# A change to a kernel

A Trainium2 kernel in raw Bass. Each change is traced through the code before it is run; then its result is given, and at the end why.

## The inputs

From the reference program:

~~~python
kernel_name = 'mk_vit_tower_postln_d1_tok_img1024_r4_00a3bc'
~~~

The reference program's inputs, by name, type and shape:

~~~text
x: float32 [64, 3, 96, 96]
L0_tok_W: float32 [256, 768]
L0_tok_b: float32 [256]
L0_tok_cls_token: float32 [1, 1, 256]
L0_tok_pos_embed: float32 [1, 37, 256]
L0_attn_Wq: float32 [256, 1024]
L0_attn_Wkv: float32 [256, 2048]
L0_attn_Wout: float32 [1024, 256]
L0_attn_b_out: float32 [256]
L0_attn_pos_emb: float32 [64, 64]
L0_ffn_router_w: float32 [256, 8]
L0_ffn_gate_w: float32 [8, 256, 256]
L0_ffn_up_w: float32 [8, 256, 256]
L0_ffn_down_w: float32 [8, 256, 256]
L0_ffn_shared_gate_w: float32 [256, 512]
L0_ffn_shared_up_w: float32 [256, 512]
L0_ffn_shared_down_w: float32 [512, 256]
~~~

## The kernel

This version passes the check below. Parts that the changes do not touch are left out, as marked.

~~~python
from contextlib import ExitStack
import concourse.bass as bass
from concourse import mybir
ALU = mybir.AluOpType
ACT = mybir.ActivationFunctionType
F32 = mybir.dt.float32
I16 = mybir.dt.int16
I32 = mybir.dt.int32
U32 = mybir.dt.uint32
AX_X = mybir.AxisListType.X
def vit_tower(nc, x, tok_w, tok_b, cls_token, pos_embed, wq, wkv, wout, b_out, cope_emb,
              router_w, gate_w, up_w, down_w, sh_gate_w, sh_up_w, sh_down_w, out):
    P = 128
    IMGS, CH, SIDE, _ = x.shape
    EMB, PD = tok_w.shape
    TOK = pos_embed.shape[1]
    PATCH = 16
    NPH = SIDE // PATCH
    KE = EMB // P
    KP = PD // P
    INNER = wq.shape[1]
    DH = cope_emb.shape[0]
    HEADS = INNER // DH
    FT = INNER // P
    NEXP, _, FF = gate_w.shape
    SH = sh_gate_w.shape[1] // FF
    TOPK = 2
    TPG = 3
    ROWS = TPG * TOK
    G = -(-IMGS // TPG)
    XR = TPG * CH * NPH
    NPAT = TPG * NPH * NPH
# ... lines 33 to 40 left out
    TOKENS = G * ROWS
    CAP = -(-G * ROWS // P) * P
    NT = (TOPK * G * ROWS - NEXP) // P + NEXP
# ... lines 44 to 46 left out
    with ExitStack() as ctx:
        def sb(name, shape, dt=F32):
            return ctx.enter_context(nc.sbuf_tensor(name, shape, dt))
        def sem(name):
            return ctx.enter_context(nc.semaphore(name))
        tokT = sb("tokT", [P, KP, EMB])
        wq_sb = sb("wq_sb", [P, KE, INNER])
        wkv_sb = sb("wkv_sb", [P, KE, 2 * INNER])
# ... lines 55 to 63 left out
        cope_nat = sb("cope_nat", [P, DH])
# ... lines 65 to 72 left out
        x_sb = sb("x_sb", [XR, PATCH * SIDE])
        xp_sb = sb("xp_sb", [XR, NPH, PATCH * PATCH])
        patT = sb("patT", [P, 2, NPH, XR])
        hT = sb("hT", [P, KE, TPG, TOK])
        htok = sb("htok", [P, EMB])
        qT = sb("qT", [P, FT, ROWS])
        qBD = sb("qBD", [P, FT, 2, ROWS])
        kT = sb("kT", [P, FT, ROWS])
# ... lines 81 to 116 left out
        topi = sb("topi", [P, 8], U32)
# ... lines 118 to 121 left out
        earlier = sb("earlier", [P, NEXP])
# ... lines 123 to 126 left out
        ids = sb("ids", [P, TOPK], U32)
        rec = sb("rec", [P, REC])
        slotu = sb("slotu", [P, TOPK], U32)
# ... lines 130 to 132 left out
        hidT = sb("hidT", [P, 2, KE, P])
# ... lines 134 to 136 left out
        no_ids = sb("no_ids", [P, SLOTS // P], U32)
        tile_no = sb("tile_no", [P, NT])
        past = sb("past", [P, NT, NEXP])
        cnt = sb("cnt", [P, 3, NEXP])
        tl = sb("tl", [P, 3, NT])
        tile_expert = sb("tile_expert", [P, NT], I32)
# ... lines 143 to 148 stand in the diff
        xg = attn[:].rearrange("p h b j -> p (h b j)")[:, :4 * EMB].rearrange("p (b e) -> p b e", b=4)
        NB = 4
        last_a = wkv_sb[:].rearrange("p k n -> p (k n)")
# ... lines 152 to 154 left out
        recc = wq_sb[:].rearrange("p k n -> p (k n)")[:, :NB * REC].rearrange("p (b e) -> p b e", b=NB)
# ... lines 156 to 161 left out
        ids_d = nc.dram_tensor("ids_d", [SLOTS, 1], U32, kind="Internal").ap()
        y_d = nc.dram_tensor("y_d", [TOPK * TOKENS, EMB], F32, kind="Internal").ap()
        ps_g = ctx.enter_context(nc.psum_tensor("ps_g", [P, 2, 512], F32))
        ps_t = ctx.enter_context(nc.psum_tensor("ps_t", [P, 2, 512], F32))
        ps_e = ctx.enter_context(nc.psum_tensor("ps_e", [P, 2, 512], F32))
        ps_s = ctx.enter_context(nc.psum_tensor("ps_s", [P, 512], F32))
        ps_acc = ctx.enter_context(nc.psum_tensor("ps_acc", [P, 512], F32))
        w_tok = sem("w_tok")
        w_q = sem("w_q")
        w_kv = sem("w_kv")
# ... lines 172 to 184 left out
        hT_ready = sem("hT_ready")
        qk_done = sem("qk_done")
        qk_sb = sem("qk_sb")
# ... lines 188 to 193 left out
        v_ready = sem("v_ready")
        ht_done = sem("ht_done")
        ht_sb = sem("ht_sb")
# ... lines 197 to 206 left out
        res1_done = sem("res1_done")
# ... lines 208 to 217 left out
        hid_ready = sem("hid_ready")
        hidt_done = sem("hidt_done")
        hidt_sb = sem("hidt_sb")
# ... lines 221 to 223 left out
        sum_read = sem("sum_read")
        rec_ready = sem("rec_ready")
        h1_stored = sem("h1_stored")
        rec_stored = sem("rec_stored")
        ids_stored = sem("ids_stored")
        ids_zeroed = sem("ids_zeroed")
# ... lines 230 to 235 stand in the diff
        tile_xt = sem("tile_xt")
        tile_xt_sb = sem("tile_xt_sb")
        tile_gu = sem("tile_gu")
# ... lines 239 to 244 left out
        tile_stored = [sem(f"tile_stored_{i}") for i in range(4)]
# ... lines 246 to 260 left out
        NFF = SH
        N_CONSTS = 17
        def first(g):
            return isinstance(g, int) and g == 0
# ... lines 265 to 270 left out
        def apart(eng):
            eng.nop(nofuse=True)
        block = ctx.enter_context(nc.Block())
        @block.sync
        def _(sp):
            def load_x(g, row):
                if not first(g):
                    sp.wait_ge(xp_ready, g)
                sp.dma_start(x_sb[:, :], x_rows[bass.ds(row, XR), :]).then_inc(x_in, 16)
            def store_rows(g, row):
                sp.wait_ge(h1_ready, g + 1)
                for j in range(TOPK):
                    sp.dma_start(h1_d[bass.ds(row + j * TOKENS, ROWS), :], h1[:ROWS]).then_inc(h1_stored, 16)
                sp.wait_ge(rec_ready, g + 1)
                sp.dma_start(rec_d[bass.ds(row, ROWS), :], rec[:ROWS]).then_inc(rec_stored, 16)
# ... lines 286 to 290 left out
            for h in range(2):
                sp.dma_start(cope_nat[DH * h:DH * h + DH, :], cope_emb).then_inc(w_small, 16)
            sp.dma_start(wq_sb[:, :, :], wq.rearrange("(t p) n -> p t n", p=P)).then_inc(w_q, 16)
            sp.dma_start(wkv_sb[:, :, :], wkv.rearrange("(t p) n -> p t n", p=P)).then_inc(w_kv, 16)
# ... lines 295 to 297 left out
            for t in range(KE):
                rows = slice(P * t, P * t + P)
                for j, w in enumerate((sh_gate_w, sh_up_w)):
                    sp.dma_start(sgu_sb[:, :, t, j, :], w[rows, :].rearrange("p (s f) -> p s f", f=FF)
                                 ).then_inc(w_ffn, 16)
                for j, w in enumerate((gate_w, up_w)):
# ... lines 304 to 310 left out
            load_x(1, XR)
            with sp.Fori(2, G - 1) as t:
                load_x(t, t * XR)
                store_rows(t - 2, (t - 2) * ROWS)
            load_x(G - 1, (IMGS - TPG) * CH * NPH)
            for g in range(G - 3, G):
                store_rows(g, g * ROWS)
            def load_ids(t, b):
                slot = nc.sync.value_load(tile_slot[0:1, bass.ds(t, 1)], min_val=0, max_val=SLOTS - P)
                sp.dma_start(ids_in[:, b:b + 1], ids_d[bass.ds(slot, P), :]).then_inc(tile_ids[b], 16)
# ... lines 321 to 332 left out
            def load_rec(g, row, b):
                sp.dma_start(recc[:ROWS, b], rec_d[bass.ds(row, ROWS), :]).then_inc(rec_in[b], 16)
                for j in range(TOPK):
                    sp.dma_start(yc[:ROWS, b, j], y_d[bass.ds(row + j * TOKENS, ROWS), :]).then_inc(rec_in[b], 16)
            def store(g, row, b, lo):
                sp.wait_ge(out_ready, g + 1)
                n = (ROWS - lo) // 16 * 16
                sp.dma_start(out_rows[bass.ds(row, n), :], outc[lo:lo + n, b]).then_inc(stored[b], 16)
# ... lines 341 to 343 left out
            for b in range(4):
                sp.wait_ge(tile_stored[b], 16 * -(-(NT - b) // 4))
            for g in range(NB):
                load_rec(g, g * ROWS, g)
            with sp.Fori(0, (G - 2) // NB - 1) as four:
                for b in range(NB):
                    g = four * NB + b
# ... lines 351 to 364 left out
        def _(pool):
            for buf in (qBD, cope_bd, gate):
# ... lines 367 to 377 left out
            for table, pattern, row in ((slot0, [[CAP, NEXP]], 0), (tile_no, [[1, NT]], 0), (idf, [[0, 1]], 1)):
# ... lines 379 to 392 left out
            def regroup(g):
                pool.wait_ge(x_in, g * 16 + 16)
                if not first(g):
                    pool.wait_ge(xt_done, g * 2)
                apart(pool)
                nc.gpsimd.tensor_copy(xp_sb[:, :, :].rearrange("p r (i w) -> p r i w", w=PATCH),
                                      x_sb[:, :].rearrange("p (i r w) -> p r i w", r=NPH, w=PATCH)
                                      ).then_inc(xp_ready, 1)
            def stage1(g):
                pool.wait_ge(ht_sb, g + 1)
                if first(g):
# ... lines 404 to 408 left out
            def scatter(f):
                pool.wait_ge(rec_ready, f + 1)
                apart(pool)
                for j in range(TOPK):
                    nc.gpsimd.indirect_dma_start(
                        ids_d[:, :], bass.IndirectOffsetOnAxis(ap=slotu[:ROWS, j:j + 1], axis=0),
# ... lines 415 to 419 left out
            with pool.Fori(1, G - 1) as t:
# ... lines 421 to 426 left out
            scatter(G - 2)
            norm(G - 1, var1, ve1, rs1, rstd1)
            scatter(G - 1)
# ... lines 430 to 437 stand in the diff
                apart(pool)
# ... lines 439 to 464 stand in the diff
                                        ).then_inc(rstd2, 1)
            with pool.Fori(0, G) as t:
# ... lines 467 to 481 stand in the diff
                pt = patT[:, :, :, :].rearrange("p h c (b k r) -> p h c b k r", b=TPG, k=CH)
                for m in range(KE):
                    for k in range(KP):
# ... lines 485 to 503 stand in the diff
                    for i in range(HB):
                        h = HB * s + i
                        mm = nc.tensor.matmul(banks[:ROWS, i // 4, i % 4 * ROWS:(i % 4 + 1) * ROWS],
                                              qBD[:, h // 2, h % 2], kT[:, h // 2], start=True, stop=True)
                    mm.then_inc(sim_done, 1)
            def cope_and_v(g):
                for f in range(FT):
                    c = f % 4 * 2 * SLP
                    mm = nc.tensor.matmul(ps_e[:ROWS, f // 4, c:c + 2 * SLP], qT[:, f], cope_bd[:, :, :],
                                          start=True, stop=True)
                mm.then_inc(cope_done, 1)
                for s, bank in enumerate([ps_g[:, 0], ps_g[:, 1]]):
                    for k in range(KE):
                        mm = nc.tensor.matmul(bank[:ROWS], hT[:, k],
                                              wkv_sb[:, k, INNER + 512 * s:INNER + 512 * s + 512],
                                              start=(k == 0), stop=(k == KE - 1))
                    mm.then_inc(v_done, 1)
                for k in range(KE):
                    mm = nc.tensor.transpose(ps_t[:ROWS, 1, k * P:(k + 1) * P],
                                             hT[:, k].rearrange("p b t -> p (b t)"), ident[:])
                mm.then_inc(ht_done, 1)
            def attend(g, ahead):
                if ahead is not None:
                    pe.wait_ge(sim_sb, ahead * 2 + 2)
                pe.wait_ge(attn_ready, g + 1)
                for s in range(4):
                    bank = (ps_g[:, s] if s < 2 else ps_t[:, s - 2])
                    for i in range(4):
                        mm = nc.tensor.transpose(bank[:ROWS, i * ROWS:(i + 1) * ROWS], attn[:ROWS, 4 * s + i],
                                                 ident[:ROWS, :ROWS])
                    mm.then_inc(at_done, 1)
                pe.wait_ge(v_ready, g * 2 + 2)
                for odd in range(2):
                    for h in range(odd, HEADS, 2):
# ... lines 538 to 540 left out
                        mm = nc.tensor.matmul(ps_e[odd * DH:odd * DH + DH, f // 4, f % 4 * ROWS:(f % 4 + 1) * ROWS],
                                              v_sb[:ROWS, h * DH:h * DH + DH], attnT[:ROWS, h],
# ... lines 543 to 545 left out
                if first(g):
                    pe.wait_ge(w_o, 32)
                for f in range(FT):
                    if f % 4 == 0:
                        pe.wait_ge(ot_sb, g * 2 + f // 4 + 1)
# ... lines 551 to 560 stand in the diff
                mm.then_inc(h1t_done, 1)
                pe.wait_ge(h1t_sb, f + 1)
                for k in range(KE):
# ... lines 564 to 571 stand in the diff
                                              start=(k == 0), stop=(k == KE - 1))
# ... lines 573 to 586 stand in the diff
                    for k in range(KE):
# ... lines 588 to 593 stand in the diff
                nc.tensor.matmul(ps_s[:ROWS, EMB:EMB + NEXP], ones[:ROWS, :ROWS], earlier[:ROWS],
                                 start=False, stop=True).then_inc(rank_done, 1)
            pe.wait_ge(w_tok, 16)
            pe.wait_ge(consts, N_CONSTS)
            for s, bank in enumerate([ps_g[:, 0], ps_g[:, 1], ps_t[:, 0]]):
                for j in range(2):
                    for m in range(KE):
                        mm = nc.tensor.transpose(bank[:, j * EMB + m * P:j * EMB + m * P + P],
# ... lines 602 to 604 left out
            for m in range(KE):
                mm = nc.tensor.transpose(ps_t[:, 1, m * (TOK + 2):(m + 1) * (TOK + 2)],
                                         pe_nat[:, m * P:(m + 1) * P], ident[:TOK + 2, :TOK + 2])
            mm.then_inc(setup_t, 1)
# ... lines 609 to 627 stand in the diff
            x_banks = [ps_s, ps_acc]
            def transpose_x(t, turn, b):
                pe.wait_ge(tile_x[b], turn * 16 + 16)
                for k in range(KE):
                    mm = nc.tensor.transpose(x_banks[b % 2][:, k * P:(k + 1) * P], xg[:, b, k * P:(k + 1) * P],
                                             ident[:])
                mm.then_inc(tile_xt, 1)
            def expert(t):
                return nc.tensor.value_load(tile_expert[0:1, bass.ds(t, 1)], min_val=0, max_val=NEXP - 1)
            def gate_up_tile(t, i, e):
                pe.wait_ge(tile_xt_sb, t + 1)
                for k in range(KE):
                    mm = nc.tensor.matmul(ps_g[:, i], xgT[:, i, k],
# ... lines 641 to 658 stand in the diff
                                          down_sb[:, bass.ds(e, 1), k].rearrange("p o f -> p (o f)"),
                                          start=(k == 0), stop=(k == KE - 1))
# ... lines 661 to 690 stand in the diff
                    if not first(g):
                        act.wait_ge(logits, g)
                    nc.scalar.copy(split(simS, 0, TOK)[:, 2 * s:2 * s + 2],
                                   banks[:ROWS, :, :4 * ROWS].rearrange("p k (h r) -> p k h r", h=4)[:, :, :, :TOK]
                                   ).then_inc(sim_first, 1)
            def score_tanh(g):
                act.wait_ge(sim_sb, g * 2 + 2)
                nc.scalar.activation(th[:ROWS], simS[:ROWS], ACT.Tanh, scale=0.5 * SCALE).then_inc(tanh_sb, 1)
            def v_and_h(g):
                for s, bank in enumerate([ps_g[:, 0], ps_g[:, 1]]):
                    act.wait_ge(v_done, g * 2 + s + 1)
                    nc.scalar.copy(v_sb[:ROWS, 512 * s:512 * s + 512], bank[:ROWS]).then_inc(v_ready, 1)
                act.wait_ge(ht_done, g + 1)
                if not first(g):
                    act.wait_ge(res1_done, g)
                nc.scalar.copy(htok[:ROWS], ps_t[:ROWS, 1, :EMB]).then_inc(ht_sb, 1)
            def attend(g):
                for s in range(2):
                    act.wait_ge(o_done, g * 2 + s + 1)
                    nc.scalar.copy(oT[:, 4 * s:4 * s + 4],
                                   ps_e[:, s, :4 * ROWS].rearrange("p (f r) -> p f r", f=4)).then_inc(ot_sb, 1)
            def softmax_exp(g):
                act.wait_ge(logits, g + 1)
                nc.scalar.activation(ex[:ROWS], lg[:ROWS], ACT.Exp).then_inc(exp_ready, 1)
            def spread(g):
# ... lines 716 to 722 stand in the diff
                def gate_tanh(i):
                    act.wait_ge(gu_done, f * NFF + i + 1)
                    nc.scalar.activation(thg[:ROWS, i % 2], ps_g[:ROWS, (i + 1) % 2, :FF], ACT.Tanh, scale=0.5
                                         ).then_inc(thg_ready, 1)
                gate_tanh(0)
                act.wait_ge(rlg_ready, f + 1)
# ... lines 729 to 762 stand in the diff
                nc.scalar.copy(xgT[:, i], x_banks[i][:, :EMB].rearrange("p (k r) -> p k r", k=KE)
                               ).then_inc(tile_xt_sb, 1)
# ... lines 765 to 785 stand in the diff
                def __init__(self, sem, per):
                    self.sem, self.per, self.n = sem, per, 0
                def did(self, ins):
# ... lines 789 to 799 left out
            def embed(g):
                dve.wait_ge(emb_done, g + 1)
                for m in range(KE):
                    src = ps_t[:, 0, m * NPAT:(m + 1) * NPAT].rearrange("p (c b r) -> p c b r", c=NPH, b=TPG)
                    dst = hT[:, m, :, 1:].rearrange("p b (r c) -> p c b r", c=NPH)
                    pos = posb[:, m, 1:].rearrange("p (r c) -> p c r", c=NPH).unsqueeze(2).to_broadcast(
                        [P, NPH, TPG, NPH])
                    V.tensor_tensor(dst, src, pos, ALU.add).then_inc(hT_ready, 1)
# ... lines 808 to 810 left out
            def scores(g):
                for s, banks in enumerate([ps_g, ps_t]):
                    dve.wait_ge(sim_first, g * 2 + s + 1)
                    src = banks[:ROWS, :, :4 * ROWS].rearrange("p k (h r) -> p k h r", h=4)
                    dst = split(simS, 0, TOK)[:, 2 * s:2 * s + 2]
                    for b in range(1, TPG):
                        apart(dve)
                        own = own_img[:ROWS, b:b + 1].unsqueeze(2).unsqueeze(3).to_broadcast([ROWS, 2, 4, TOK])
                        ins = V.copy_predicated(dst, own, src[:, :, :, b * TOK:(b + 1) * TOK])
                        if b < TPG - 1:
                            A.did(ins)
                            A.settle(g)
                        else:
                            ins.then_inc(sim_sb, 1)
            def cope(g, part):
                if part == 0:
                    dve.wait_ge(tanh_sb, g + 1)
                    A.did(V.tensor_scalar(gate[:ROWS, :, 1:1 + TOK], th[:ROWS], -0.5, 0.5, ALU.mult, ALU.add))
                if part == 1:
# ... lines 830 to 832 left out
                if part == 2:
# ... lines 834 to 839 left out
                if part == 3:
                    A.settle(g)
                    A.did(V.tensor_scalar(flat(dE), flat(dI), 62, None, ALU.bitwise_and))
                    for n, d in enumerate(SHIFTS):
# ... lines 844 to 848 left out
                if part == 4:
                    dve.wait_ge(cope_done, g + 1)
                    for n, d in enumerate(SHIFTS):
                        A.settle(g)
                        apart(dve)
                        A.did(V.copy_predicated(table[:, :, :, 0:SL - d], halves(bit[:, n], 0, SL - d),
                                                table[:, :, :, d:SL]))
                if part == 5:
# ... lines 857 to 860 left out
                    apart(dve)
                    A.did(V.copy_predicated(halves(nb, 0, TOK), halves(qpos, 0, TOK), table[:, :, :, 2:2 + TOK]))
                    A.did(V.tensor_scalar(flat(q).bitcast(U32), flat(q).bitcast(U32), 0x7FFFFFFF, None,
                                          ALU.bitwise_and))
                if part == 6:
# ... lines 866 to 881 left out
            def attention(g):
                keep = same_img[:ROWS].rearrange("p b j -> p (b j)").unsqueeze(1).to_broadcast([ROWS, 4, ROWS])
                for s in range(4):
                    bank = (ps_g[:, s] if s < 2 else ps_t[:, s - 2])
                    dve.wait_ge(at_done, g * 4 + s + 1)
                    V.tensor_tensor(attnT[:ROWS, 4 * s:4 * s + 4],
                                    bank[:ROWS, :4 * ROWS].rearrange("p (h r) -> p h r", h=4), keep, ALU.mult
                                    ).then_inc(at_sb, 1)
            def softmax_norm(g):
                dve.wait_ge(exp_ready, g + 1)
                S.did(V.tensor_reduce(den[:ROWS], ex[:ROWS], AX_X, ALU.add))
                S.settle(g)
                S.did(V.reciprocal(rden[:ROWS], den[:ROWS]))
                S.settle(g)
                V.tensor_tensor(lg[:ROWS], ex[:ROWS], rden[:ROWS].unsqueeze(2).to_broadcast([ROWS, HEADS, TOK]),
                                ALU.mult).then_inc(weights, 1)
            def norm1(g):
                dve.wait_ge(proj_done, g + 1)
                dve.wait_ge(htok_ready, g + 1)
                V.tensor_tensor(res1[:ROWS], ps_s[:ROWS, :EMB], htok[:ROWS], ALU.add).then_inc(res1_done, 1)
                dve.wait_ge(res1_done, g + 1)
                S.did(V.bn_stats(st1[:ROWS], res1[:ROWS]))
                S.settle(g)
                apart(dve)
                S.did(V.bn_aggr(mv1[:ROWS], st1[:ROWS]))
                S.settle(g)
                V.tensor_scalar(ve1[:ROWS], mv1[:ROWS, 1:2], EPS, None, ALU.add).then_inc(var1, 1)
                if not first(g):
                    dve.wait_ge(h1_stored, g * 16 * TOPK)
                    dve.wait_ge(h1t_done, g)
                dve.wait_ge(rstd1, g + 1)
                V.tensor_scalar(h1[:ROWS], res1[:ROWS], mv1[:ROWS, 0:1], rs1[:ROWS], ALU.subtract, ALU.mult
                                ).then_inc(h1_ready, 1)
                S.end()
            def router(f, part):
                if part == 0:
                    dve.wait_ge(rout_done, f + 1)
                    F.did(V.tensor_reduce(rmax[:ROWS], ps_s[:ROWS, :NEXP], AX_X, ALU.max))
                    F.settle(f)
                    V.tensor_scalar(rlg[:ROWS], ps_s[:ROWS, :NEXP], rmax[:ROWS], None, ALU.subtract
                                    ).then_inc(rlg_ready, 1)
                if part == 1:
# ... lines 924 to 928 left out
                    apart(dve)
                    F.did(V.max(top[:ROWS], rsc[:ROWS]))
                    F.settle(f)
                    apart(dve)
# ... lines 933 to 940 left out
            def hidden_sum(f):
                if not first(f):
# ... lines 943 to 945 left out
                V.tensor_tensor(rec[:ROWS, :EMB], ps_acc[:ROWS, :EMB], h1[:ROWS], ALU.add).then_inc(sum_read, 1)
                F.did(V.tensor_copy(rec[:ROWS, EMB:EMB + TOPK], top[:ROWS, :TOPK]))
            def slots(f):
                dve.wait_ge(rank_done, f + 1)
                F.did(V.tensor_tensor(slot8[:ROWS], ps_s[:ROWS, EMB:EMB + NEXP], slot0[:ROWS], ALU.add))
# ... lines 951 to 962 left out
            def hidden(f, i):
                bank = ps_g[:ROWS, (i + 1) % 2]
                dve.wait_ge(thg_ready, f * NFF + i + 1)
                F.did(V.scalar_tensor_tensor(sg[:ROWS, i % 2], thg[:ROWS, i % 2], 1.0, bank[:, :FF],
                                             ALU.add, ALU.mult))
                F.settle(f)
# ... lines 969 to 984 stand in the diff
            V.tensor_copy(posT[:], ps_t[:, 1, :KE * (TOK + 2)].rearrange("p (m t) -> p m t", m=KE)
                          ).then_inc(tables, 1)
            dve.wait_ge(tables, 1)
            for m in range(KE):
                V.tensor_scalar(posb[:, m, 1:], posT[:, m, 1:TOK], posT[:, m, TOK:TOK + 1], None, ALU.add
                                ).then_inc(tables, 1)
                V.tensor_tensor(hT[:, m, :, 0:1], posT[:, m, 0:1].unsqueeze(1).to_broadcast([P, TPG, 1]),
                                posT[:, m, TOK + 1:].unsqueeze(1).to_broadcast([P, TPG, 1]), ALU.add
                                ).then_inc(tables, 1)
            for h in range(2):
                part = slice(DH * h, DH * h + DH)
                V.tensor_copy(cope_bd[part, h, :SL], cope_nat[part, SL - 1::-1]).then_inc(tables, 1)
            dve.wait_ge(consts, N_CONSTS)
            V.tensor_copy(own_img[:], same_img[:, :, 0]).then_inc(tables, 1)
# ... lines 999 to 1020 stand in the diff
            ffn(G - 1, None)
            W = Steps(dve_tab, 0)
            dve.wait_ge(counted, 1)
            tiles_of, through, one8 = cnt[:, 0], cnt[:, 1], cnt[:, 2]
            W.did(V.tensor_scalar(tiles_of, ps_s[:, EMB:EMB + NEXP], (P - 1) / 2, 1.0 / P, ALU.add, ALU.mult))
# ... lines 1026 to 1031 left out
            by_tile = [P, NT, NEXP]
# ... lines 1033 to 1051 left out
            def hidden_tile(t, i):
                dve.wait_ge(tile_tanh, t + 1)
                V.scalar_tensor_tensor(sg[:, i], thg[:, i], 1.0, ps_g[:, i, :FF], ALU.add, ALU.mult
                                       ).then_inc(dve_tile, 1)
                dve.wait_ge(dve_tile, t + 1)
                V.scalar_tensor_tensor(hid[:, i], sg[:, i], 0.5, ps_g[:, i, FF:], ALU.mult, ALU.mult
                                       ).then_inc(tile_hid, 1)
            def y_tile(t, turn, b):
                if turn is not None:
                    dve.wait_ge(tile_stored[(b + 2) % 4], turn * 16)
# ... lines 1062 to 1067 left out
            with dve.Fori(1, NT // 4) as four:
                for b in range(4):
                    hidden_tile(four * 4 + b + 1, (b + 1) % 2)
                    y_tile(four * 4 + b, four + b // 2, b)
            hidden_tile(NT - 1, 1)
            y_tile(NT - 2, NT // 4, 0)
            y_tile(NT - 1, NT // 4, 1)
            L = Steps(dve_last, 4)
            def add_experts(turn, b):
                g = turn * NB + b
                dve.wait_ge(rec_in[b], (turn + 1) * 16 * (1 + TOPK))
# ... lines 1079 to 1085 left out
                apart(dve)
                L.did(V.bn_stats(stc[:ROWS, b], res))
                L.settle(g)
                apart(dve)
                L.did(V.bn_aggr(mvc[:ROWS, b], stc[:ROWS, b]))
                L.settle(g)
                V.tensor_scalar(vec[:ROWS, bass.ds(g, 1)], mvc[:ROWS, b, 1:2], EPS, None, ALU.add).then_inc(var2, 1)
                L.end()
            def norm2(turn, b):
                g = turn * NB + b
                if not first(turn):
                    dve.wait_ge(stored[b], turn * 32)
                dve.wait_ge(rstd2, g + 1)
                V.tensor_scalar(outc[:ROWS, b], resc[:ROWS, b], mvc[:ROWS, b, 0:1], rsc2[:ROWS, bass.ds(g, 1)],
# ... lines 1100 to 1133 left out
~~~

## The check

Each version is built for the chip and then run in the instruction-level simulator with its race detector on. The run must end, and the outputs must be finite and agree with the reference within bounds. A version can fail by a data race, a semaphore race, a deadlock, NaN or inf, wrong values, a read of memory that it has not written, or a refusal by the build. The simulator fills memory that was never written with NaN and refuses most reads of bytes that still belong to an earlier tile.

## Change 1, to the kernel above

~~~diff
--- before.py
+++ after.py
@@ -143,6 +143,7 @@
         tile_slot = sb("tile_slot", [P, NT], I32)
         ids_in = sb("ids_in", [P, 4], U32)
         ids_t = sb("ids_t", [P, 4], U32)
+        ids_y = sb("ids_y", [P, 4], U32)
         spare = attnT[:].rearrange("p h r -> p (h r)")
         xgT = spare[:, :4 * P].rearrange("p (i k r) -> p i k r", i=2, k=KE)
         y_sb = spare[:, 4 * P:4 * P + 2 * EMB].rearrange("p (i e) -> p i e", i=2)
@@ -230,6 +231,7 @@
         counted = sem("counted")
         tiles_ready = sem("tiles_ready")
         ids_taken = sem("ids_taken")
+        ids_kept = sem("ids_kept")
         xg_zeroed = sem("xg_zeroed")
         tile_ids = [sem(f"tile_ids_{i}") for i in range(4)]
         tile_x = [sem(f"tile_x_{i}") for i in range(4)]
@@ -430,8 +432,6 @@
             LAST_ID = TOPK * TOKENS - 1
             def gather_x(t, turn, b):
                 pool.wait_ge(tile_ids[b], turn * 16 + 16)
-                if not first(turn):
-                    pool.wait_ge(tile_stored[b], turn * 16)
                 apart(pool)
                 nc.gpsimd.tensor_copy(ids_t[:, b:b + 1], ids_in[:, b:b + 1]).then_inc(ids_taken, 1)
                 pool.wait_ge(ids_taken, t + 1)
@@ -439,26 +439,41 @@
                 nc.gpsimd.indirect_dma_start(xg[:, b], None, h1_d[:, :],
                                              bass.IndirectOffsetOnAxis(ap=ids_t[:, b:b + 1], axis=0),
                                              bounds_check=LAST_ID, oob_is_err=False).then_inc(tile_x[b], 16)
+            def keep_ids(t, turn, b):
+                pool.wait_ge(tile_x[b], turn * 16 + 16)
+                if not first(turn):
+                    pool.wait_ge(tile_stored[b], turn * 16)
+                apart(pool)
+                nc.gpsimd.tensor_copy(ids_y[:, b:b + 1], ids_t[:, b:b + 1]).then_inc(ids_kept, 1)
+                pool.wait_ge(ids_kept, t + 1)
             def scatter_y(t, b):
                 pool.wait_ge(tile_y_sb, t + 1)
                 apart(pool)
-                nc.gpsimd.indirect_dma_start(y_d[:, :], bass.IndirectOffsetOnAxis(ap=ids_t[:, b:b + 1], axis=0),
+                nc.gpsimd.indirect_dma_start(y_d[:, :], bass.IndirectOffsetOnAxis(ap=ids_y[:, b:b + 1], axis=0),
                                              y_sb[:, b % 2], None, bounds_check=LAST_ID, oob_is_err=False
                                              ).then_inc(tile_stored[b], 16)
             pool.wait_ge(h1_stored, 16 * TOPK * G)
             nc.gpsimd.memset(xg[:], 0.0).then_inc(xg_zeroed, 1)
             pool.wait_ge(xg_zeroed, 1)
-            gather_x(0, 0, 0)
-            gather_x(1, 0, 1)
+            for t in range(4):
+                gather_x(t, 0, t)
             for b in range(4):
-                gather_x(b + 2, (b + 2) // 4, (b + 2) % 4)
+                keep_ids(b, 0, b)
+                pool.wait_ge(tile_xt, b + 1)
+                gather_x(b + 4, 1, b)
                 scatter_y(b, b)
-            with pool.Fori(1, NT // 4) as four:
+            with pool.Fori(1, NT // 4 - 1) as four:
                 for b in range(4):
-                    gather_x(four * 4 + b + 2, four + (b + 2) // 4, (b + 2) % 4)
+                    keep_ids(four * 4 + b, four, b)
+                    pool.wait_ge(tile_xt, four * 4 + b + 1)
+                    gather_x(four * 4 + b + 4, four + 1, b)
                     scatter_y(four * 4 + b, b)
-            scatter_y(NT - 2, 0)
-            scatter_y(NT - 1, 1)
+            for t in range(NT - 6, NT):
+                keep_ids(t, t // 4, t % 4)
+                if t + 4 < NT:
+                    pool.wait_ge(tile_xt, t + 1)
+                    gather_x(t + 4, t // 4 + 1, t % 4)
+                scatter_y(t, t % 4)
             def norm_last(g):
                 pool.wait_ge(var2, g + 1)
                 nc.gpsimd.tensor_tensor(rsc2[:ROWS, bass.ds(g, 1)], vec[:ROWS, bass.ds(g, 1)], neg_half[:ROWS], ALU.pow
@@ -467,15 +482,15 @@
                 norm_last(t)
         @block.tensor
         def _(pe):
-            def project(g):
-                if not first(g):
-                    pe.wait_ge(v_ready, g * 2)
-                    pe.wait_ge(ht_sb, g)
+            def embed(g):
+                if not isinstance(g, int) or g > 1:
+                    pe.wait_ge(res1_done, g - 1)
+                    pe.wait_ge(sum_read, g - 1)
                 pe.wait_ge(xp_ready, g + 1)
                 apart(pe)
-                for half in range(2):
+                for half, bank in enumerate([ps_s, ps_acc]):
                     for c in range(NPH):
-                        mm = nc.tensor.transpose(ps_g[:, half, c * XR:(c + 1) * XR],
+                        mm = nc.tensor.transpose(bank[:, c * XR:(c + 1) * XR],
                                                  xp_sb[:, c, P * half:P * half + P], ident[:XR, :XR])
                     mm.then_inc(xt_done, 1)
                 pe.wait_ge(xt_sb, g * 2 + 2)
@@ -485,19 +500,23 @@
                         mm = nc.tensor.matmul(ps_t[:, 0, m * NPAT:(m + 1) * NPAT], tokT[:, k, m * P:(m + 1) * P],
                                               pt[:, k % 2, :, :, k // 2, :], start=(k == 0), stop=(k == KP - 1))
                 mm.then_inc(emb_done, 1)
-                pe.wait_ge(hT_ready, (g + 1) * KE)
-                if first(g):
-                    pe.wait_ge(w_q, 16)
-                    pe.wait_ge(w_kv, 16)
-                banks = [ps_t[:, 1], ps_g[:, 0], ps_g[:, 1], ps_t[:, 0]]
-                for s, bank in enumerate(banks):
-                    w = wq_sb if s < 2 else wkv_sb
-                    for f in range(4):
-                        c = (4 * (s % 2) + f) * P
-                        for k in range(KE):
-                            mm = nc.tensor.matmul(bank[:, f * ROWS:(f + 1) * ROWS], w[:, k, c:c + P],
-                                                  hT[:, k], start=(k == 0), stop=(k == KE - 1))
-                    mm.then_inc(qk_done, 1)
+            def qk(g, s):
+                if s == 0:
+                    pe.wait_ge(hT_ready, (g + 1) * KE)
+                    if not first(g):
+                        pe.wait_ge(ht_sb, g)
+                        pe.wait_ge(v_ready, g * 2)
+                    else:
+                        pe.wait_ge(w_q, 16)
+                        pe.wait_ge(w_kv, 16)
+                bank = [ps_t[:, 1], ps_g[:, 0], ps_g[:, 1], ps_t[:, 0]][s]
+                w = wq_sb if s < 2 else wkv_sb
+                for f in range(4):
+                    c = (4 * (s % 2) + f) * P
+                    for k in range(KE):
+                        mm = nc.tensor.matmul(bank[:, f * ROWS:(f + 1) * ROWS], w[:, k, c:c + P],
+                                              hT[:, k], start=(k == 0), stop=(k == KE - 1))
+                mm.then_inc(qk_done, 1)
             def score(g):
                 pe.wait_ge(qk_sb, g * 4 + 4)
                 for s, banks in enumerate([ps_g, ps_t]):
@@ -551,10 +570,9 @@
                     mm = nc.tensor.matmul(ps_s[:ROWS, :EMB], oT[:, f], wout_sb[:, f, :],
                                           start=(f == 0), stop=(f == FT - 1))
                 mm.then_inc(proj_done, 1)
-            def ffn(f, after):
+            def ffn(f, after, ahead):
                 pe.wait_ge(h1_ready, f + 1)
-                if after is not None:
-                    pe.wait_ge(v_ready, after * 2 + 2)
+                pe.wait_ge(v_ready, after * 2 + 2)
                 for k in range(KE):
                     mm = nc.tensor.transpose(ps_g[:, 0, k * ROWS:(k + 1) * ROWS], h1[:ROWS, k * P:(k + 1) * P],
                                              ident[:ROWS, :ROWS])
@@ -564,8 +582,7 @@
                     mm = nc.tensor.matmul(ps_s[:ROWS, :NEXP], h1T[:, k], rw_sb[:, k, :],
                                           start=(k == 0), stop=(k == KE - 1))
                 mm.then_inc(rout_done, 1)
-                if after is not None:
-                    pe.wait_ge(ht_sb, after + 1)
+                pe.wait_ge(ht_sb, after + 1)
                 def gate_up(i):
                     for k in range(KE):
                         mm = nc.tensor.matmul(ps_g[:ROWS, (i + 1) % 2], h1T[:, k], sgu_sb[:, i, k],
@@ -573,14 +590,17 @@
                     mm.then_inc(gu_done, 1)
                 gate_up(0)
                 gate_up(1)
+                if ahead is not None:
+                    qk(ahead, 0)
                 for i in range(NFF):
                     pe.wait_ge(hid_ready, f * NFF + i + 1)
                     for k in range(KE):
-                        mm = nc.tensor.transpose(ps_t[:, i % 2, k * ROWS:(k + 1) * ROWS],
+                        mm = nc.tensor.transpose([ps_t[:, 0], ps_s][i][:, k * ROWS:(k + 1) * ROWS],
                                                  hid[:ROWS, i % 2, k * P:(k + 1) * P], ident[:ROWS, :ROWS])
                     mm.then_inc(hidt_done, 1)
-                    if i + 2 < NFF:
-                        gate_up(i + 2)
+                    if ahead is not None and i == NFF - 1:
+                        qk(ahead, 1)
+                for i in range(NFF):
                     pe.wait_ge(hidt_sb, f * NFF + i + 1)
                     if i == 0:
                         pe.wait_ge(sum_read, f + 1)
@@ -588,6 +608,9 @@
                         mm = nc.tensor.matmul(ps_acc[:ROWS, :EMB], hidT[:, i % 2, k, :ROWS], sdown_sb[:, i * KE + k],
                                               start=(i == 0 and k == 0), stop=(i == NFF - 1 and k == KE - 1))
                 mm.then_inc(ffn_done, 1)
+                if ahead is not None:
+                    qk(ahead, 2)
+                    qk(ahead, 3)
                 pe.wait_ge(chosen_ready, f + 1)
                 nc.tensor.matmul(ps_s[:ROWS, EMB:EMB + NEXP], earlier_than[:ROWS, :ROWS], chosen[:ROWS],
                                  start=True, stop=False)
@@ -609,19 +632,33 @@
             pe.wait_ge(setup_sb, 3)
             pe.wait_ge(tables, 8)
             pe.wait_ge(zeroed, 3)
-            project(0)
+            embed(0)
+            for part in range(4):
+                qk(0, part)
             score(0)
             pe.wait_ge(sim_sb, 2)
             cope_and_v(0)
+            embed(1)
             pe.wait_ge(w_ffn, N_W_FFN)
-            with pe.Fori(1, G) as t:
-                project(t)
+            for part in range(4):
+                qk(1, part)
+            score(1)
+            attend(0, 1)
+            cope_and_v(1)
+            embed(2)
+            with pe.Fori(2, G - 1) as t:
+                ffn(t - 2, t - 1, t)
                 score(t)
                 attend(t - 1, t)
                 cope_and_v(t)
-                ffn(t - 1, t)
+                embed(t + 1)
+            ffn(G - 3, G - 2, G - 1)
+            score(G - 1)
+            attend(G - 2, G - 1)
+            cope_and_v(G - 1)
+            ffn(G - 2, G - 1, None)
             attend(G - 1, None)
-            ffn(G - 1, None)
+            ffn(G - 1, G - 1, None)
             pe.wait_ge(rec_ready, G)
             nc.tensor.matmul(ps_s[:, EMB:EMB + NEXP], ones[:ROWS, :], earlier[:ROWS], start=True, stop=True
                              ).then_inc(counted, 1)
@@ -641,18 +678,17 @@
                                           gu_sb[:, bass.ds(e, 1), k].rearrange("p o j f -> p (o j f)"),
                                           start=(k == 0), stop=(k == KE - 1))
                 mm.then_inc(tile_gu, 1)
-            def tile(turn, b, last):
+            def tile(turn, b, ahead):
                 t, i = turn * 4 + b, b % 2
-                e = expert(t)
-                if not last:
-                    transpose_x(t + 1, turn + (b + 1) // 4, (b + 1) % 4)
                 pe.wait_ge(tile_hid, t + 1)
                 for k in range(KE):
                     mm = nc.tensor.transpose(ps_t[:, i, k * P:(k + 1) * P], hid[:, i, k * P:(k + 1) * P], ident[:])
                 mm.then_inc(tile_hidt, 1)
-                if not last:
-                    e_next = expert(t + 1)
-                    gate_up_tile(t + 1, 1 - i, e_next)
+                if ahead >= 3:
+                    transpose_x(t + 3, turn + (b + 3) // 4, (b + 3) % 4)
+                if ahead >= 2:
+                    gate_up_tile(t + 2, i, expert(t + 2))
+                e = expert(t)
                 pe.wait_ge(tile_hidt_sb, t + 1)
                 for k in range(KE):
                     mm = nc.tensor.matmul(ps_e[:, i, :EMB], hidT[:, i, k],
@@ -661,30 +697,33 @@
                 mm.then_inc(tile_y, 1)
             pe.wait_ge(tiles_ready, 1)
             transpose_x(0, 0, 0)
+            transpose_x(1, 0, 1)
             gate_up_tile(0, 0, expert(0))
-            with pe.Fori(0, NT // 4) as four:
+            transpose_x(2, 0, 2)
+            gate_up_tile(1, 1, expert(1))
+            with pe.Fori(0, NT // 4 - 1) as four:
                 for b in range(4):
-                    tile(four, b, False)
-            tile(NT // 4, 0, False)
-            tile(NT // 4, 1, True)
+                    tile(four, b, 3)
+            for t in range(NT - 6, NT):
+                tile(t // 4, t % 4, min(3, NT - 1 - t))
         @block.scalar
         def _(act):
-            def project(g):
-                for half in range(2):
+            def embed(g):
+                for half, bank in enumerate([ps_s, ps_acc]):
                     act.wait_ge(xt_done, g * 2 + half + 1)
-                    nc.scalar.copy(patT[:, half], ps_g[:, half, :NPH * XR].rearrange("p (c n) -> p c n", n=XR)
+                    nc.scalar.copy(patT[:, half], bank[:, :NPH * XR].rearrange("p (c n) -> p c n", n=XR)
                                    ).then_inc(xt_sb, 1)
-                banks = [ps_t[:, 1], ps_g[:, 0], ps_g[:, 1], ps_t[:, 0]]
-                for s, bank in enumerate(banks):
-                    act.wait_ge(qk_done, g * 4 + s + 1)
-                    src = bank[:, :4 * ROWS].rearrange("p (f r) -> p f r", f=4)
-                    if s < 2:
-                        fs = slice(4 * s, 4 * s + 4)
-                        nc.scalar.copy(qBD[:DH, fs, 0], src[:DH])
-                        nc.scalar.copy(qBD[DH:, fs, 1], src[DH:])
-                        nc.scalar.copy(qT[:, fs], src).then_inc(qk_sb, 1)
-                    else:
-                        nc.scalar.copy(kT[:, 4 * (s - 2):4 * (s - 2) + 4], src).then_inc(qk_sb, 1)
+            def qk(g, s):
+                bank = [ps_t[:, 1], ps_g[:, 0], ps_g[:, 1], ps_t[:, 0]][s]
+                act.wait_ge(qk_done, g * 4 + s + 1)
+                src = bank[:, :4 * ROWS].rearrange("p (f r) -> p f r", f=4)
+                if s < 2:
+                    fs = slice(4 * s, 4 * s + 4)
+                    nc.scalar.copy(qBD[:DH, fs, 0], src[:DH])
+                    nc.scalar.copy(qBD[DH:, fs, 1], src[DH:])
+                    nc.scalar.copy(qT[:, fs], src).then_inc(qk_sb, 1)
+                else:
+                    nc.scalar.copy(kT[:, 4 * (s - 2):4 * (s - 2) + 4], src).then_inc(qk_sb, 1)
             def score(g):
                 for s, banks in enumerate([ps_g, ps_t]):
                     act.wait_ge(sim_done, g * 2 + s + 1)
@@ -716,7 +755,7 @@
                 act.wait_ge(weights, g + 1)
                 nc.scalar.copy(attn[:ROWS], lg[:ROWS].unsqueeze(2).to_broadcast([ROWS, HEADS, TPG, TOK])
                                ).then_inc(attn_ready, 1)
-            def ffn(f):
+            def ffn(f, ahead):
                 act.wait_ge(h1t_done, f + 1)
                 nc.scalar.copy(h1T[:], ps_g[:, 0, :KE * ROWS].rearrange("p (k r) -> p k r", k=KE)
                                ).then_inc(h1t_sb, 1)
@@ -729,34 +768,50 @@
                 nc.scalar.activation(rexp[:ROWS], rlg[:ROWS], ACT.Exp, accum_out=rsum[:ROWS]
                                      ).then_inc(rexp_ready, 1)
                 gate_tanh(1)
+                if ahead is not None:
+                    qk(ahead, 0)
                 for i in range(NFF):
                     act.wait_ge(hidt_done, f * NFF + i + 1)
-                    nc.scalar.copy(hidT[:, i % 2, :, :ROWS], ps_t[:, i % 2, :KE * ROWS].rearrange("p (k r) -> p k r", k=KE)
+                    nc.scalar.copy(hidT[:, i % 2, :, :ROWS],
+                                   [ps_t[:, 0], ps_s][i][:, :KE * ROWS].rearrange("p (k r) -> p k r", k=KE)
                                    ).then_inc(hidt_sb, 1)
-                    if i + 2 < NFF:
-                        gate_tanh(i + 2)
+                if ahead is not None:
+                    for part in range(1, 4):
+                        qk(ahead, part)
             act.wait_ge(setup_t, 3)
             for s, bank in enumerate([ps_g[:, 0], ps_g[:, 1], ps_t[:, 0]]):
                 nc.scalar.copy(tokT[:, 2 * s:2 * s + 2], bank.rearrange("p (j e) -> p j e", j=2)
                                ).then_inc(setup_sb, 1)
             act.wait_ge(zeroed, 3)
-            project(0)
-            score(0)
-            score_tanh(0)
-            v_and_h(0)
-            with act.Fori(1, G) as t:
-                project(t)
+            def middle(t):
                 softmax_exp(t - 1)
                 score(t)
                 spread(t - 1)
                 score_tanh(t)
                 attend(t - 1)
                 v_and_h(t)
-                ffn(t - 1)
+            embed(0)
+            for part in range(4):
+                qk(0, part)
+            score(0)
+            score_tanh(0)
+            v_and_h(0)
+            embed(1)
+            for part in range(4):
+                qk(1, part)
+            middle(1)
+            embed(2)
+            with act.Fori(2, G - 1) as t:
+                ffn(t - 2, t)
+                middle(t)
+                embed(t + 1)
+            ffn(G - 3, G - 1)
+            middle(G - 1)
+            ffn(G - 2, None)
             softmax_exp(G - 1)
             spread(G - 1)
             attend(G - 1)
-            ffn(G - 1)
+            ffn(G - 1, None)
             x_banks = [ps_s, ps_acc]
             def x_in_sbuf(t, i):
                 act.wait_ge(tile_xt, t + 1)
@@ -765,21 +820,25 @@
             def tanh_tile(t, i):
                 act.wait_ge(tile_gu, t + 1)
                 nc.scalar.activation(thg[:, i], ps_g[:, i, :FF], ACT.Tanh, scale=0.5).then_inc(tile_tanh, 1)
-            def tile(t, i, last):
-                if not last:
-                    x_in_sbuf(t + 1, 1 - i)
+            def tile(t, i, ahead):
                 act.wait_ge(tile_hidt, t + 1)
                 nc.scalar.copy(hidT[:, i], ps_t[:, i, :EMB].rearrange("p (k r) -> p k r", k=KE)
                                ).then_inc(tile_hidt_sb, 1)
-                if not last:
-                    tanh_tile(t + 1, 1 - i)
+                if ahead >= 3:
+                    x_in_sbuf(t + 3, 1 - i)
+                if ahead >= 2:
+                    tanh_tile(t + 2, i)
             x_in_sbuf(0, 0)
+            x_in_sbuf(1, 1)
             tanh_tile(0, 0)
-            with act.Fori(0, NT // 2 - 1) as pair:
+            act.wait_ge(tile_gu, 1)
+            x_in_sbuf(2, 0)
+            tanh_tile(1, 1)
+            with act.Fori(0, NT // 2 - 2) as pair:
                 for i in range(2):
-                    tile(pair * 2 + i, i, False)
-            tile(NT - 2, 0, False)
-            tile(NT - 1, 1, True)
+                    tile(pair * 2 + i, i, 3)
+            for t in range(NT - 4, NT):
+                tile(t, t % 2, min(3, NT - 1 - t))
         @block.vector
         def _(dve):
             class Steps:
@@ -969,16 +1028,28 @@
                 V.scalar_tensor_tensor(hid[:ROWS, i % 2], sg[:ROWS, i % 2], 0.5, bank[:, FF:],
                                        ALU.mult, ALU.mult).then_inc(hid_ready, 1)
             def ffn(f, g):
+                def part(n):
+                    if g is not None:
+                        cope(g, n)
+                part(4)
                 router(f, 0)
                 hidden(f, 0)
                 router(f, 1)
                 hidden(f, 1)
+                part(5)
+                part(6)
                 hidden_sum(f)
-                if g is not None:
-                    cope(g, 3)
+                part(7)
                 slots(f)
-                if g is not None:
-                    cope(g, 4)
+            def middle(t):
+                softmax_norm(t - 1)
+                scores(t)
+                cope(t, 0)
+                attention(t - 1)
+                cope(t, 1)
+                cope(t, 2)
+                norm1(t - 1)
+                cope(t, 3)
             dve.nop().then_inc(sum_read, 1)
             dve.wait_ge(setup_t, 4)
             dve.wait_ge(zeroed, 3)
@@ -999,22 +1070,20 @@
             dve.wait_ge(tables, 8)
             embed(0)
             scores(0)
-            for part in range(5):
+            for part in range(4):
                 cope(0, part)
-            with dve.Fori(1, G) as t:
-                embed(t)
-                for part in range(5, 8):
-                    cope(t - 1, part)
-                softmax_norm(t - 1)
-                scores(t)
-                cope(t, 0)
-                attention(t - 1)
-                for part in range(1, 3):
-                    cope(t, part)
-                norm1(t - 1)
-                ffn(t - 1, t)
-            for part in range(5, 8):
-                cope(G - 1, part)
+            embed(1)
+            for part in range(4, 8):
+                cope(0, part)
+            middle(1)
+            embed(2)
+            with dve.Fori(2, G - 1) as t:
+                ffn(t - 2, t - 1)
+                middle(t)
+                embed(t + 1)
+            ffn(G - 3, G - 2)
+            middle(G - 1)
+            ffn(G - 2, G - 1)
             softmax_norm(G - 1)
             attention(G - 1)
             norm1(G - 1)
~~~

### Trace

**Step 1. The hunks in order.**
- SBUF gains `ids_y` [P,4] U32, 16 bytes per partition; the semaphore `ids_kept` is added.
- Pool: `gather_x` loses its `tile_stored` wait, `keep_ids` copies `ids_t` to `ids_y`, `scatter_y` reads `ids_y`, and gathers run four tiles ahead instead of two.
- PE: `project` splits into `embed` (x transposes now in `ps_s`, `ps_acc`) and `qk(g, s)`.
- PE `ffn`: hid transposes go to `ps_t[:, 0]` and `ps_s`, the `i + 2` gate_up goes, and `qk(ahead, ...)` is interleaved.
- PE main loop: `ffn(t - 2)`, `score(t)`, `attend(t - 1)`, `cope_and_v(t)`, `embed(t + 1)`.
- PE tile phase: transpose three ahead, gate_up two ahead.
- ACT and DVE take matching orders; cope part 3 moves after `norm1`, parts 4 to 7 into the next `ffn`.

**Step 2. `ids_y` and the Pool loop.** Could `ids_t` be overwritten under a gather? `keep_ids(t)` waits `tile_x[b] >= turn*16+16`, so gather t has landed; its copy is closed by `pool.wait_ge(ids_kept, t + 1)`; only then does `gather_x(t + 4)` write `ids_t`. `ids_y[b]` was last read by scatter t-4; `tile_stored[b] >= turn*16` covers it. `xg[:, b]` is rewritten after `tile_xt >= t+1`. Each of `tile_x[b]` and `tile_stored[b]` has one DMA in flight at a time, as the Trainium skill's DMA page asks. `ids_taken` counts 0..3, 4, 5, ... and `ids_kept` 0, 1, ..., both in t order.

The old tail shows NT = 4k+2. The prologue handles t = 0..3, the loop 4..NT-7, the tail NT-6..NT-1. The tail gathers NT-2 and NT-1. No tile is missed or doubled.

**Step 3. `embed` on `ps_s` and `ps_acc`.** For g = t+1 it waits `res1_done >= t` and `sum_read >= t`. `attend(t-1)` wrote `ps_s`; `norm1(t-1)` brings `res1_done` to t. `sum_read` starts at 1 by the nop, so t means `hidden_sum(t-2)` has read `ps_acc`. `slots(t-2)` reads `ps_s` earlier on DVE than `norm1(t-1)`. At g = 2 the values are 1 and 1, with no ffn yet run. ACT's reads end at `xt_sb >= 2g+2`, which PE waits for, so the following ffn may reuse both banks.

The embedding matmul writes `ps_t[:, 0]`, last read by `attention(t-1)`. The value matmuls of `attend` consume `attnT`; their wait lies in lines 538 to 540, which are left out. Independently, `norm1(t-1)` follows `attention(t-1)` on DVE, so `res1_done` closes it. `embed(1)` follows `pe.wait_ge(sim_sb, 2)`.

**Step 4. `hT`.** DVE `embed(t+1)` overwrites it after `emb_done`, which PE reaches after the V matmuls and transposes of `cope_and_v(t)`; matmuls complete in program order by the TensorE page. `qk` waits `hT_ready >= (g+1)*KE`.

**Step 5. PSUM inside the new `ffn`.** `qk(ahead, 0)` writes `ps_t[:, 1]`; its `ht_sb >= g` says ACT has taken the htok source. `qk(ahead, 1)` writes `ps_g[:, 0]` after `hid_ready` for i = 1, so `hidden(f, 1)` and its tanh have read that bank. `qk(ahead, 2)` writes `ps_g[:, 1]`, freed by hidden 0. `qk(ahead, 3)` writes `ps_t[:, 0]` after `hidt_sb`. The hid transpose into `ps_s` follows `hid_ready` 2, which DVE posts after `router(f, 0)` read the logits. The rank matmul follows ACT's `hidt_sb` 2. The list `[ps_t[:, 0], ps_s][i]` fits NFF = 2; the unconditional `gate_up(1)` with two-slot buffers agrees with it.

`score(t)` waits `qk_sb >= 4t+4`, which frees all four banks. ACT order is tanh 0, rexp, tanh 1, qk 0, hid 0, hid 1, qk 1..3; PE produces in the same order, so no cycle arises there.

**Step 6. `qT`, `qBD`, `kT`.** ACT overwrites them during ffn(t-2). Their PE readers, `score(t-1)` and `cope_and_v(t-1)`, precede the matmul that posts `qk_done`. That ordering suffices.

**Step 7. Cope order and step counters.** Does moving parts break `A`? Its sequence per group stays scores, 0..7; the loop body enters after part 3 and leaves after part 3 both times. The `ps_e` table is used in parts 4 to 6 of t-1; PE next writes `ps_e` in `attend(t-1)`, behind `attn_ready`, itself behind softmax and part 7. `lg` is rewritten in ffn after `norm1(t-2)` waited `proj_done`, hence after the spread of t-2.

**Step 8. Cross-queue deadlock.** `embed(t+1)` needs `regroup(t+1)`, which needs `load_x(t+1)`. SP issues that after `store_rows(t-2)`, which needs `rec_ready >= t-1`, from `slots(t-2)`. PE runs `ffn(t-2)` first in iteration t, so the chain closes. `embed(2)` needs `load_x(2)`, which stands before `store_rows(0)`. At t = G-2 the load of G-1 follows `store_rows(G-4)`, done by `ffn(G-4)` in that same trip. Pool's loop body (421 to 426) is left out. `scatter(t-2)` and `norm(t-1)` also depend only on work PE issues before `embed(t+1)`, so Pool orders with such lags run.

`h1` is rewritten by `norm1(t-1)` after `h1_stored` and `h1t_done`; both come from group t-2, served earlier in trip t.

**Step 9. Tile phase.** `transpose_x(t+3)` reuses the bank of t+1; `gate_up(t+1)` in tile t-1 already waited `tile_xt_sb >= t+2`. In the prologue `transpose_x(2)` follows `gate_up(0)`'s wait for 1. `xgT[1-i]` is refilled after `tile_xt >= t+4`, a transpose later than `gate_up(t+1)`. `gate_up(t+2)` writes `ps_g[:, i]` after `tile_hid >= t+1`, so both readers of t are finished; `thg[:, i]` is covered through the same link. `hid[:, i]` is rewritten after the tanh of t+2, behind the hid transposes of t. `ps_e[:, i]`: DVE does y(t-2) before hidden(t), whose `tile_hid` PE waits for.

Progress: `transpose_x(t+3)` needs gather t+3, issued by Pool in trip t-1 ahead of `scatter_y(t-1)`. PE's loop ends at NT-7 and its tail covers NT-6 on; ahead is 3 at NT-4, 2 at NT-3, 1 at NT-2. ACT's pair loop ends at NT-5 and its tail starts at NT-4. The counts agree.

**Step 10. Legality.** The `ids_y` copy is an SBUF copy on Pool. ACT reads PSUM in fp32. More `value_load` calls are emitted on PE, about 20 against 12; the Trainium skill does not say how many registers there are, so this stays a small risk.

**Step 11. Weighing.** No fault was found. The riskiest new access is `embed`'s transpose into `ps_s`/`ps_acc` between two groups' work, closed by `pe.wait_ge(res1_done, g - 1)` and `pe.wait_ge(sum_read, g - 1)`. What remains uncertain is the left-out Pool and SP lines. The forecast is a pass.

Verdict before the run: it passes the check (chance of passing: 82 in 100).

### Result

The version passed the check.

## Why change 1 passed

A near version failed with a data race:

~~~text
PsumBankConflict: PSUM bank conflict (core 0): PE WRITE(ps_t) and the earlier Activation READ(ps_t) both use PSUM bank 2, partitions 0-31, and nothing orders them: the earlier instruction is Activation instruction #49 and engine PE is only synchronized with Activation instructions through #45.
Prior Instruction I-2374 : ACT TensorCopy wait:S[hidt_done]>=R[Activation_tmp_2355] out=[dt.float32@hidT_set:[[512, 128], [128, 2], [1, 111]]] in=[dt.float32@ps_t_set:[[1024, 128], [1, 222]]]  update:S[hidt_sb]++1
[cut]
~~~

From that version to this one:

~~~diff
--- before.py
+++ after.py
@@ -596,5 +596,5 @@
                     pe.wait_ge(hid_ready, f * NFF + i + 1)
                     for k in range(KE):
-                        mm = nc.tensor.transpose(ps_t[:, 0, (KE * i + k) * ROWS:(KE * i + k + 1) * ROWS],
+                        mm = nc.tensor.transpose([ps_t[:, 0], ps_s][i][:, k * ROWS:(k + 1) * ROWS],
                                                  hid[:ROWS, i % 2, k * P:(k + 1) * P], ident[:ROWS, :ROWS])
                     mm.then_inc(hidt_done, 1)
@@ -774,5 +774,5 @@
                     act.wait_ge(hidt_done, f * NFF + i + 1)
                     nc.scalar.copy(hidT[:, i % 2, :, :ROWS],
-                                   ps_t[:, 0, KE * i * ROWS:KE * (i + 1) * ROWS].rearrange("p (k r) -> p k r", k=KE)
+                                   [ps_t[:, 0], ps_s][i][:, :KE * ROWS].rearrange("p (k r) -> p k r", k=KE)
                                    ).then_inc(hidt_sb, 1)
                 if ahead is not None:
~~~

The easiest place to break is the pair of hid transposes in PE `ffn`. The change splits the loop: the old one met `pe.wait_ge(hidt_sb, f * NFF + i + 1)` after each transpose, with banks `ps_t[:, i % 2]`. Now both i = 0 and i = 1 are issued before any `hidt_sb` wait, and `ps_t[:, 1]` is not free for the second, since `qk(ahead, 0)` takes it. Between them PE waits only on `hid_ready`, a DVE count that says nothing of ACT's copy of the first.

`[ps_t[:, 0], ps_s][i]` keeps the second write off the bank ACT reads. `ps_s` is free then: DVE read the logits in `router(f, 0)` before `hidden(f, 1)` posts `hid_ready`, and the rank matmul comes after both `hidt_sb` waits.

The near version put both transposes in `ps_t[:, 0]` at disjoint columns. Its message names an ACT copy of `ps_t`, 222 columns (KE * ROWS), waiting on `hidt_done` and posting `hidt_sb`, against a PE write in bank 2. The PE instruction is not named; by elimination it is the i = 1 transpose, since `qk(ahead, 3)`, the next writer there, waits `hidt_sb` first. The rule is in the message and on the Trainium skill's PSUM page: two engines collide by bank and quadrant, even on different bytes.

On a chip. No chip run of this version is shown, and a pass in the simulator leaves that open.

The trace in hindsight. The forecast was right. Step 5 decided it: it places the hid transposes in `ps_t[:, 0]` and `ps_s` and closes the earlier reader of `ps_s`. It never says, though, that the two must differ because no `hidt_sb` wait stands between them; step 11 ranked `embed`'s banks as riskiest instead.

Recounted and agreeing: loop ends NT-7 (PE, Pool) and NT-5 (ACT), and 20 against 12 `value_load` calls. The pass settles step 10's register doubt for the build. Step 8 rested on Pool's left-out loop body and step 7 on left-out cope parts; the run bears them out for this simulator only.

To carry over. When a loop of write, wait, read is split so that several PSUM writes precede the first wait on the reader, check that each write shares no bank and quadrant with a read by the other engine that nothing orders against it; disjoint columns in one bank and quadrant do not suffice.
